# Transformer block: conditioned RMSNorm, rotary multi-query attention, gated SiLU MLP

A Trainium2 kernel in raw Bass, and a series of changes to it. Each change is traced through the code, then its result is given.

The kernel splits most float32 matmul operands into a rounded high part and a low remainder and sums products of the parts on the tensor engine. A loop of eight passes, one per batch, runs on four engines. Tensor projects, transposes and scores, scalar evacuates banks and takes exponentials, vector rotates, reduces and normalises, and gpsimd forms low parts and spreads the row maxima into `q_t`. After the loop come the output projection, the second norm and the gated MLP, each over two halves of the tokens. Weight chunks stream through the six-slot ring `w_s`; scalar cuts each chunk into `w_h` and gpsimd forms `w_l`. All order between engines comes from counting semaphores, with two-bank PSUM rings guarded by `a_full`/`a_free`, `v_full`/`v_free` and `s_full`/`s_free`.

## The inputs

The reference program's inputs, by name, type and shape:

~~~text
x: float32 [8, 128, 256]
pos_BxS: int32 [8, 128]
cond_2048: float32 [8, 256]
L0_cond_ln1_w: float32 [256]
L0_cond_ln1_tw: float32 [256, 256]
L0_cond_ln2_w: float32 [256]
L0_cond_ln2_tw: float32 [256, 256]
L0_cond_Wq: float32 [256, 256]
L0_cond_Wk: float32 [32, 256]
L0_cond_Wv: float32 [32, 256]
L0_cond_Wo: float32 [256, 256]
L0_cond_Wg: float32 [1024, 256]
L0_cond_Wu: float32 [1024, 256]
L0_cond_Wd: float32 [256, 1024]
~~~

## The kernel

This version passes the check below.

~~~python
from contextlib import ExitStack
import numpy as np
import concourse.bass as bass
from concourse import mybir
F32 = mybir.dt.float32
F32R = mybir.dt.float32r
I32 = mybir.dt.int32
ALU = mybir.AluOpType
ACT = mybir.ActivationFunctionType
AX = mybir.AxisListType
P = 128
B, S, D = 8, 128, 256
HEADS, HD = 8, 32
INTER = 1024
EPS = 1e-6
ROPE_BASE = 10000.0
T = B * S
KT = D // P
QKV = HEADS * HD + 2 * HD
NR = HEADS + 1
HALF = HD // 2
PAIRS = B // 2
HT = T // 2
HB = B // 2
IT = INTER // P
WIDE = 512
SCALE = float(np.float32(1.0) / np.sqrt(np.float32(HD)))
TWO_PI = 2.0 * np.pi
def _cut(x, bits):
    e = np.floor(np.log2(x)) - (bits - 1)
    return float(np.floor(x / 2.0 ** e) * 2.0 ** e)
PI_1 = _cut(TWO_PI, 9)
PI_2 = _cut(TWO_PI - PI_1, 9)
PI_3 = float(np.float32(TWO_PI - PI_1 - PI_2))
ROUND = 1.5 * 2.0 ** 23
COARSE = 256.0
PI_LOW = float(np.nextafter(np.float32(np.pi), np.float32(0)))
C_COND, C_LN1, C_LN2, C_FREQ = 0, KT * B, KT * B + KT, KT * B + 2 * KT
C_SMALL = C_FREQ + HALF
C_IDENT, C_MASK, C_SEL = 0, P, P + HEADS
C_CONST = C_SEL + 2 * P
CHUNKS = 1 + 3 * (IT // 2)
W_RING = 6
WARM_UPS = (9, 3, 2)
STACK = 3
KD = STACK * HD
QK_RING = 4
TAB_STEPS = 13
POOL_WEIGHTS = (1, 2, 1, 1, 1, 1, 0, 0)
SIN_TABLE = "trig_and_small"
MROWS = 2 * 2 * HEADS
assert KD + MROWS == P
def block_program(nc, smalls, pos, x_t, tw1, tw2, wqkv, weights, consts, out_t):
    with ExitStack() as ctx:
        def sb(name, shape, dt=F32):
            return ctx.enter_context(nc.sbuf_tensor(name, shape, dt))
        def sem(name):
            return ctx.enter_context(nc.semaphore(name))
        small = sb("small", [P, C_SMALL])
        pos_i = sb("pos_i", [P, B], I32)
        const = sb("const", [P, C_CONST])
        x = sb("x", [P, KT, T])
        tw1_s = sb("tw1_s", [P, KT, D])
        tw2_s = sb("tw2_s", [P, KT, D])
        wqkv_s, wqkv_h, wqkv_l = (sb("wqkv_" + n, [P, KT, QKV], d) for n, d in (("s", F32), ("h", F32R), ("l", F32R)))
        w_s = sb("w_s", [P, W_RING, WIDE])
        w_h = sb("w_h", [P, CHUNKS, WIDE], F32R)
        w_l = sb("w_l", [P, CHUNKS, WIDE], F32R)
        ones = sb("ones", [P, P])
        eps = sb("eps", [P, 1])
        gain1 = sb("gain1", [P, KT, B])
        gain2 = sb("gain2", [P, KT, B])
        norm = sb("norm", [P, KT, HT])
        norm_h = sb("norm_h", [P, KT, T], F32R)
        norm_l = sb("norm_l", [P, KT, T], F32R)
        square = sb("square", [P, KT, HT])
        angle = sb("angle", [P, B, HALF])
        turns = sb("turns", [P, B, HALF])
        wrap = sb("wrap", [P, 2, B, HALF])
        trig = sb("trig", [P, 3, B, HALF])
        rms_ln = sb("rms_ln", [P, B])
        rstd1 = sb("rstd1", [P, B])
        by_cos = sb("by_cos", [P, NR, HD])
        by_sin = sb("by_sin", [P, NR, HD])
        turned = sb("turned", [P, 2, NR, HD])
        parts = sb("parts", [P, 2, NR, STACK, HD], F32R)
        v = sb("v", [P, B, HD])
        q_t = sb("q_t", [P, QK_RING, HEADS, S], F32R)
        k_t = sb("k_t", [P, QK_RING, S], F32R)
        top = sb("top", [P, 2, 2, HEADS])
        top_parts = sb("top_parts", [P, 2, 2, 2, HEADS], F32R)
        top_t = sb("top_t", [P, 2, S])
        prob = sb("prob", [P, 2, HEADS, S])
        sum_ln = sb("sum_ln", [P, KT * S])
        sum_inv = sb("sum_inv", [P, 2, KT * S])
        ctx_n = sb("ctx_n", [P, 2, KT, S])
        ctx_h = sb("ctx_h", [P, KT, T], F32R)
        ctx_l = sb("ctx_l", [P, KT, T], F32R)
        rstd2 = sb("rstd2", [P, HT])
        gate = sb("gate", [P, 2, WIDE])
        act = sb("act", [P, 2, WIDE])
        act_h = sb("act_h", [P, 3, WIDE], F32R)
        act_l = sb("act_l", [P, 3, WIDE], F32R)
        def bank(name):
            return ctx.enter_context(nc.psum_tensor(name, [P, WIDE], F32))
        a_ring = [bank(f"a_ring{i}") for i in range(2)]
        v_ring = [bank(f"v_ring{i}") for i in range(2)]
        s_ring = [bank(f"s_ring{i}") for i in range(2)]
        qkv_bank = bank("qkv_bank")
        pv_bank = bank("pv_bank")
        ld_small, ld_pos, ld_tw1, ld_tw2 = sem("ld_small"), sem("ld_pos"), sem("ld_tw1"), sem("ld_tw2")
        ld_x = [sem(f"ld_x{i}") for i in range(PAIRS)]
        ld_wqkv, ld_const = sem("ld_wqkv"), sem("ld_const")
        ld_w = [sem(f"ld_w{i}") for i in range(W_RING)]
        ones_ready, eps_ready, sel_ready = sem("ones_ready"), sem("eps_ready"), sem("sel_ready")
        scale1_done, scale2_done, gain1_ready, gain2_ready = sem("scale1_done"), sem("scale2_done"), sem("gain1_ready"), sem("gain2_ready")
        tab_step = sem("tab_step")
        trig_ready, table_ready = sem("trig_ready"), sem("table_ready")
        sq_ready, ss_done, ln1_ready, rstd1_ready = sem("sq_ready"), sem("ss_done"), sem("ln1_ready"), sem("rstd1_ready")
        xg_ready, xh_ready, xl_ready = sem("xg_ready"), sem("xh_ready"), sem("xl_ready")
        xg_late_ready, xl_late_ready = sem("xg_late_ready"), sem("xl_late_ready")
        wqkvh_ready, wqkvl_ready = sem("wqkvh_ready"), sem("wqkvl_ready")
        wh_ready, wl_ready = sem("wh_ready"), sem("wl_ready")
        qkv_done, qkv_read = sem("qkv_done"), sem("qkv_read")
        rope_step = sem("rope_step")
        turned_ready, hi_ready, lo_ready = sem("turned_ready"), sem("hi_ready"), sem("lo_ready")
        a_full, a_free = sem("a_full"), sem("a_free")
        v_full, v_free = sem("v_full"), sem("v_free")
        top_hi, top_ready, rows_ready, top_t_ready = sem("top_hi"), sem("top_ready"), sem("rows_ready"), sem("top_t_ready")
        s_full, s_free = sem("s_full"), sem("s_free")
        pv_done, sumln_ready, suminv_ready, ctxn_ready, ctxh_ready, ctxl_ready = (
            sem("pv_done"), sem("sumln_ready"), sem("suminv_ready"), sem("ctxn_ready"), sem("ctxh_ready"), sem("ctxl_ready"))
        wo1_done, x2_ready = sem("wo1_done"), sem("x2_ready")
        sq2_ready, xg2_ready, rstd2_ready = sem("sq2_ready"), sem("xg2_ready"), sem("rstd2_ready")
        h2_ready, h2h_ready, h2l_ready = sem("h2_ready"), sem("h2h_ready"), sem("h2l_ready")
        acth_ready, actl_ready = sem("acth_ready"), sem("actl_ready")
        down_done = sem("down_done")
        down0_done = sem("down0_done")
        y_ready, stored = sem("y_ready"), sem("stored")
        ident = const[:, C_IDENT:C_IDENT + P]
        def toks(b, n=1):
            return slice(b * S, (b + n) * S)
        def half(h):
            return slice(h * HT, (h + 1) * HT)
        def gate_chunk(i):
            return 1 + 3 * (i // 2)
        def qkv_of(b):
            return {1: s_ring[1], 2: s_ring[0]}.get(b, qkv_bank)
        def pv_of(b):
            return qkv_bank if b >= B - 3 and b % 2 else pv_bank
        A_ORDER, V_ORDER = [], []
        for s in range(B):
            A_ORDER += [("k", s), ("q", s, 0), ("q", s, 1)]
            if s % 2 == 0 and s >= 2:
                A_ORDER.append(("top", s // 2 - 1))
            V_ORDER += [("s1", s, 0), ("s1", s, 1)]
        A_ORDER += [("top", PAIRS - 1), ("ss", 0)]
        V_ORDER += [("wo", 0, 0), ("wo", 0, 1)]
        for h in range(2):
            for i in range(IT):
                A_ORDER.append(("g", h, i))
                V_ORDER.append(("u", h, i))
                if h == 0 and i == 4:
                    A_ORDER.append(("ss", 1))
        A_AT = {k: n for n, k in enumerate(A_ORDER)}
        V_AT = {k: n for n, k in enumerate(V_ORDER)}
        y_parts = [(0, half(0)), (1, half(0)), (0, half(1)), (1, toks(HB, 2)), (1, toks(HB + 2, 2))]
        block = ctx.enter_context(nc.Block())
        @block.sync
        def _(sp):
            sp.dma_start(small[:, :], smalls).then_inc(ld_small, 16)
            sp.dma_start(tw1_s[:, :, :], tw1.rearrange("(k p) n -> p k n", p=P)).then_inc(ld_tw1, 16)
            xd = x_t.rearrange("(k p) n -> p k n", p=P)
            for p in range(PAIRS):
                sp.dma_start(x[:, :, toks(2 * p, 2)], xd[:, :, toks(2 * p, 2)]).then_inc(ld_x[p], 16)
                if p == 0:
                    sp.dma_start(wqkv_s[:, :, :], wqkv.rearrange("(k p) n -> p k n", p=P)).then_inc(ld_wqkv, 16)
            sp.dma_start(const[:, :], consts).then_inc(ld_const, 16)
            sp.dma_start(tw2_s[:, :, :], tw2.rearrange("(k p) n -> p k n", p=P)).then_inc(ld_tw2, 16)
            for n in range(CHUNKS):
                if n >= W_RING:
                    sp.wait_ge(wl_ready, n - W_RING + 1)
                sp.dma_start(w_s[:, n % W_RING, :], weights[:, n, :]).then_inc(ld_w[n % W_RING], 16)
            od = out_t.rearrange("(k p) n -> p k n", p=P)
            for n, (m, cols) in enumerate(y_parts):
                sp.wait_ge(y_ready, n + 1)
                sp.dma_start(od[:, m, cols], x[:, m, cols]).then_inc(stored, 16)
            sp.wait_ge(stored, 16 * len(y_parts))
        @block.tensor
        def _(pe):
            def a_slot(key):
                n = A_AT[key]
                if n >= 2:
                    pe.wait_ge(a_free, n - 1)
                return a_ring[n % 2]
            def v_slot(key):
                n = V_AT[key]
                if n >= 2:
                    pe.wait_ge(v_free, n - 1)
                return v_ring[n % 2]
            def three_pass(dst, pairs, first=True, last=True):
                terms = [t for wh, wl, xh, xl in pairs for t in ((wh, xh), (wh, xl), (wl, xh))]
                for n, (w, d) in enumerate(terms):
                    mm = pe.matmul(dst, w, d, start=first and n == 0, stop=last and n == len(terms) - 1)
                return mm
            def scales(tw, ld, dst, done):
                pe.wait_ge(ld, 16)
                for m in range(KT):
                    for k in range(KT):
                        mm = pe.matmul(dst[:, m * B:(m + 1) * B], tw[:, k, m * P:(m + 1) * P],
                                       small[:, C_COND + k * B:C_COND + (k + 1) * B], start=k == 0, stop=k == KT - 1)
                mm.then_inc(done, 1)
            def project(b):
                pe.wait_ge(xh_ready, b // 2 + 1)
                if b < 2:
                    pe.wait_ge(xl_ready, 1)
                else:
                    pe.wait_ge(xl_late_ready, b // 2)
                if b >= 3:
                    pe.wait_ge(qkv_read, 1 if b == 3 else b)
                dst = qkv_of(b)[:, 0:QKV]
                terms = [t for k in range(KT) for t in (
                    (norm_h[:, k, toks(b)], wqkv_h[:, k, :]), (norm_l[:, k, toks(b)], wqkv_h[:, k, :]),
                    (norm_h[:, k, toks(b)], wqkv_l[:, k, :]))]
                for n, (w, d) in enumerate(terms):
                    mm = pe.matmul(dst, w, d, start=n == 0, stop=n == len(terms) - 1)
                mm.then_inc(qkv_done, 1)
            def turn_key(b):
                pe.wait_ge(hi_ready, 2 * (b + 1))
                pe.wait_ge(lo_ready, 2 * (b + 1))
                dst = a_slot(("k", b))
                pe.transpose(dst[0:KD, 0:S], parts[:, b % 2, HEADS, :, :].rearrange("p a d -> p (a d)").bitcast(F32),
                             ident).then_inc(a_full, 1)
            def turn_queries(b, g):
                dst = a_slot(("q", b, g))
                for j in range(4):
                    mm = pe.transpose(dst[0:KD, j * S:(j + 1) * S],
                                      parts[:, b % 2, 4 * g + j, :, :].rearrange("p a d -> p (a d)").bitcast(F32), ident)
                mm.then_inc(a_full, 1)
            def scores(b, g):
                pe.wait_ge(a_free, A_AT[("q", b, g)] + 1)
                dst = v_slot(("s1", b, g))
                for j in range(4):
                    mm = pe.matmul(dst[:, j * S:(j + 1) * S], q_t[0:KD, b % QK_RING, 4 * g + j, :], k_t[0:KD, b % QK_RING, :],
                                   start=True, stop=True)
                mm.then_inc(v_full, 1)
            def turn_top(p):
                pe.wait_ge(top_ready, p + 1)
                dst = a_slot(("top", p))
                pe.matmul(dst[KD:P, 0:S], top_parts[:, p % 2, :, :, :].rearrange("p a b h -> p (a b h)").bitcast(F32),
                          ident, start=True, stop=True, tile_position=(0, KD)).then_inc(a_full, 1)
            def scores_t(b, g):
                pe.wait_ge(rows_ready, 2 * b + g + 1)
                n = 2 * b + g
                if n >= 2:
                    pe.wait_ge(s_free, n - 1)
                elif n == 0:
                    pe.wait_ge(qkv_read, 3)
                dst = s_ring[n % 2][:, :]
                heads = slice(4 * g, 4 * g + 4)
                pe.matmul(dst, k_t[:, b % QK_RING, :], q_t[:, b % QK_RING, heads, :].rearrange("p h t -> p (h t)"),
                          start=True, stop=True).then_inc(s_full, 1)
            def values(b):
                pe.wait_ge(s_free, 2 * b + 2)
                if b == B - 3:
                    pe.wait_ge(qkv_read, B)
                elif b >= 1:
                    pe.wait_ge(ctxn_ready, b if b < B - 3 else b - 1)
                for n, w in enumerate((v[:, b, :], ones[:, 0:HD])):
                    for t in range(KT):
                        for j in range(4):
                            at = n * KT * S + t * S
                            mm = pe.matmul(pv_of(b)[HD * j:HD * (j + 1), at:at + S], w, prob[:, b % 2, 4 * t + j, :],
                                           start=True, stop=True, tile_position=(0, HD * j))
                mm.then_inc(pv_done, 1)
            def out_project(h, m):
                pe.wait_ge(wl_ready, 1)
                pe.wait_ge(ctxh_ready, HB * (h + 1))
                pe.wait_ge(ctxl_ready, HB * (h + 1))
                dst = pv_of(B - 2 + m) if h else v_slot(("wo", h, m))
                cols = [slice(k * D + m * P, k * D + (m + 1) * P) for k in range(KT)]
                three_pass(dst[:, :], [(w_h[:, 0, cols[k]], w_l[:, 0, cols[k]], ctx_h[:, k, half(h)], ctx_l[:, k, half(h)])
                                       for k in range(KT)]).then_inc(wo1_done if h else v_full, 1)
            def sum_squares(h):
                dst = a_slot(("ss", h))
                for k in range(KT):
                    pe.wait_ge(sq2_ready, KT * h + k + 1)
                    mm = pe.matmul(dst[:, :], ones[:, :], square[:, k, :], start=k == 0, stop=k == KT - 1)
                mm.then_inc(a_full, 1)
            def gate_up(h, i):
                if i == 0:
                    pe.wait_ge(h2h_ready, KT * (h + 1))
                    pe.wait_ge(h2l_ready, KT * (h + 1))
                pe.wait_ge(wl_ready, gate_chunk(i) + 2)
                for slot, key, n, full in ((a_slot, "g", gate_chunk(i), a_full), (v_slot, "u", gate_chunk(i) + 1, v_full)):
                    dst = slot((key, h, i))
                    cols = [slice(k * 2 * P + i % 2 * P, k * 2 * P + i % 2 * P + P) for k in range(KT)]
                    three_pass(dst[:, :], [(w_h[:, n, cols[k]], w_l[:, n, cols[k]], norm_h[:, k, half(h)], norm_l[:, k, half(h)])
                                           for k in range(KT)]).then_inc(full, 1)
            def down(h, i):
                n = h * IT + i
                chunk = gate_chunk(i) + 2
                pe.wait_ge(wl_ready, chunk + 1)
                pe.wait_ge(actl_ready, n + 1)
                if i == 0 and h == 0:
                    pe.wait_ge(s_free, 2 * B)
                if i == 0 and h == 1:
                    pe.wait_ge(y_ready, KT)
                for m in range(KT):
                    r = slice(i % 2 * D + m * P, i % 2 * D + (m + 1) * P)
                    mm = three_pass(s_ring[m][:, :], [(w_h[:, chunk, r], w_l[:, chunk, r], act_h[:, n % 3, :], act_l[:, n % 3, :])],
                                    first=i == 0, last=i == IT - 1)
                    if m == 0 and i == IT - 1:
                        mm.then_inc(down0_done, 1)
                mm.then_inc(down_done, 1)
            def warm_up(n):
                for _ in range(n):
                    pe.matmul(s_ring[0][:, 0:P], ones[:, :], ones[:, :], start=True, stop=True)
            def first_squares(p):
                pe.wait_ge(sq_ready, p + 1)
                for b in range(2):
                    for k in range(KT):
                        mm = pe.matmul(pv_bank[:, 2 * p + b:2 * p + b + 1], square[:, k, toks(2 * (p % 2) + b)], ones[:, 0:1],
                                       start=k == 0, stop=k == KT - 1)
                mm.then_inc(ss_done, 1)
            pe.wait_ge(ones_ready, 1)
            warm_up(WARM_UPS[0])
            pe.wait_ge(ld_small, 16)
            scales(tw1_s, ld_tw1, v_ring[0], scale1_done)
            first_squares(0)
            warm_up(WARM_UPS[1])
            pe.wait_ge(wqkvh_ready, 1)
            pe.wait_ge(wqkvl_ready, 1)
            project(0)
            project(1)
            scales(tw2_s, ld_tw2, v_ring[1], scale2_done)
            first_squares(1)
            warm_up(WARM_UPS[2])
            pe.wait_ge(ld_const, 16)
            for s in range(B):
                turn_key(s)
                turn_queries(s, 0)
                if s == 3:
                    pe.wait_ge(sel_ready, QK_RING // 2)
                if s >= 3:
                    scores_t(s - 3, 0)
                turn_queries(s, 1)
                if s >= 3:
                    scores_t(s - 3, 1)
                if s % 2 == 0 and s >= 2:
                    turn_top(s // 2 - 1)
                if s == 0:
                    project(2)
                    first_squares(2)
                    pe.wait_ge(gain1_ready, KT)
                    pe.wait_ge(gain2_ready, KT)
                if s == 2:
                    first_squares(3)
                scores(s, 0)
                if 1 <= s < B - 2:
                    project(s + 2)
                if s == 3:
                    pe.wait_ge(ln1_ready, PAIRS)
                if s >= B - 2:
                    scores(s, 1)
                if s >= 3:
                    values(s - 3)
                if s < B - 2:
                    scores(s, 1)
            out_project(0, 0)
            turn_top(PAIRS - 1)
            scores_t(B - 3, 0)
            out_project(0, 1)
            scores_t(B - 3, 1)
            scores_t(B - 2, 0)
            sum_squares(0)
            values(B - 3)
            scores_t(B - 2, 1)
            scores_t(B - 1, 0)
            values(B - 2)
            scores_t(B - 1, 1)
            gate_up(0, 0)
            values(B - 1)
            gate_up(0, 1)
            out_project(1, 0)
            out_project(1, 1)
            for h in range(2):
                for i in range(IT):
                    if h == 1 or i >= 2:
                        gate_up(h, i)
                    if i >= 2:
                        down(h, i - 2)
                    if h == 0 and i == 4:
                        sum_squares(1)
                down(h, IT - 2)
                down(h, IT - 1)
        @block.scalar
        def _(act_e):
            act_e.dma_start(pos_i[:, :], pos).then_inc(ld_pos, 16)
            def copy(dst, src):
                return nc.scalar.activation(dst, src, ACT.Copy)
            def cut_x(p):
                if p < 2:
                    act_e.wait_ge(xg_ready, p + 1)
                else:
                    act_e.wait_ge(xg_late_ready, p - 1)
                copy(norm_h[:, :, toks(2 * p, 2)], norm[:, :, toks(2 * (p % 2), 2)]).then_inc(xh_ready, 1)
            def square_x(p):
                act_e.wait_ge(ld_x[p], 16)
                if p >= 2:
                    act_e.wait_ge(ss_done, p - 1)
                nc.scalar.activation(square[:, :, toks(2 * (p % 2), 2)], x[:, :, toks(2 * p, 2)], ACT.Square).then_inc(sq_ready, 1)
            def cut_weight(n):
                act_e.wait_ge(ld_w[n % W_RING], 16 * (n // W_RING + 1))
                copy(w_h[:, n, :], w_s[:, n % W_RING, :]).then_inc(wh_ready, 1)
            def take(key):
                n = A_AT[key]
                act_e.wait_ge(a_full, n + 1)
                return a_ring[n % 2]
            def take_key(b):
                if b >= QK_RING:
                    act_e.wait_ge(s_full, 2 * (b - QK_RING) + 2)
                src = take(("k", b))
                copy(k_t[0:KD, b % QK_RING, :], src[0:KD, 0:S]).then_inc(a_free, 1)
            def take_queries(b, g):
                src = take(("q", b, g))
                copy(q_t[0:KD, b % QK_RING, 4 * g:4 * g + 4, :],
                     src[0:KD, :].rearrange("p (h t) -> p h t", h=4)).then_inc(a_free, 1)
            def take_top(p):
                src = take(("top", p))
                if p >= 2:
                    act_e.wait_ge(rows_ready, 4 * (p - 1))
                copy(top_t[KD:P, p % 2, :], src[KD:P, 0:S]).then_inc(a_free, 1)
            def exps(b, g):
                if b >= 2 and g == 0:
                    act_e.wait_ge(pv_done, b - 1)
                n = 2 * b + g
                act_e.wait_ge(s_full, n + 1)
                nc.scalar.activation(prob[:, b % 2, 4 * g:4 * g + 4, :], s_ring[n % 2][:, :].rearrange("p (h t) -> p h t", h=4),
                                     ACT.Exp, scale=SCALE).then_inc(s_free, 1)
            def invert_sums(b):
                act_e.wait_ge(pv_done, b + 1)
                if b >= 1:
                    act_e.wait_ge(suminv_ready, b)
                nc.scalar.activation(sum_ln[:, :], pv_of(b)[:, KT * S:2 * KT * S], ACT.Ln).then_inc(sumln_ready, 1)
                act_e.wait_ge(sumln_ready, b + 1)
                if b >= 2:
                    act_e.wait_ge(ctxn_ready, b - 1)
                nc.scalar.activation(sum_inv[:, b % 2, :], sum_ln[:, :], ACT.Exp, scale=-1.0).then_inc(suminv_ready, 1)
            def cut_ctx(b):
                act_e.wait_ge(ctxn_ready, b + 1)
                copy(ctx_h[:, :, toks(b)], ctx_n[:, b % 2, :, :]).then_inc(ctxh_ready, 1)
            def square_x2(h, m):
                if h:
                    act_e.wait_ge(a_full, A_AT[("ss", 0)] + 1)
                    act_e.wait_ge(x2_ready, m + 1)
                else:
                    act_e.wait_ge(ss_done, PAIRS)
                    act_e.wait_ge(v_free, V_AT[("wo", 0, m)] + 1)
                nc.scalar.activation(square[:, m, :], x[:, m, half(h)], ACT.Square).then_inc(sq2_ready, 1)
            def root2(h):
                src = take(("ss", h))
                if h:
                    act_e.wait_ge(h2_ready, KT * h)
                nc.scalar.activation(rstd2[:, :], src[:, :], ACT.Ln, scale=1.0 / D, bias=eps[:, 0:1]).then_inc(a_free, 1)
                act_e.wait_ge(a_free, A_AT[("ss", h)] + 1)
                nc.scalar.activation(rstd2[:, :], rstd2[:, :], ACT.Exp, scale=-0.5).then_inc(rstd2_ready, 1)
            def cut_h2(h):
                for k in range(KT):
                    act_e.wait_ge(h2_ready, KT * h + k + 1)
                    copy(norm_h[:, k, half(h)], norm[:, k, :]).then_inc(h2h_ready, 1)
            def silu(h, i):
                n = h * IT + i
                src = take(("g", h, i))
                if n >= 2:
                    act_e.wait_ge(v_free, V_AT[("u",) + divmod(n - 2, IT)] + 1)
                nc.scalar.activation(gate[:, n % 2, :], src[:, :], ACT.Silu).then_inc(a_free, 1)
            def root1(p):
                act_e.wait_ge(ss_done, p + 1)
                r = slice(2 * p, 2 * p + 2)
                nc.scalar.activation(rms_ln[:, r], pv_bank[:, r], ACT.Ln, scale=1.0 / D, bias=eps[:, 0:1]).then_inc(ln1_ready, 1)
                act_e.wait_ge(ln1_ready, p + 1)
                nc.scalar.activation(rstd1[:, r], rms_ln[:, r], ACT.Exp, scale=-0.5).then_inc(rstd1_ready, 1)
            def cut_weights(n):
                for i in range(n):
                    if chunk[0] < CHUNKS:
                        cut_weight(chunk[0])
                        chunk[0] += 1
            act_e.wait_ge(eps_ready, 1)
            nc.scalar.preload_act_table_set(SIN_TABLE)
            square_x(0)
            act_e.wait_ge(ld_wqkv, 16)
            copy(wqkv_h[:, :, :], wqkv_s[:, :, :]).then_inc(wqkvh_ready, 1)
            cut_x(0)
            act_e.wait_ge(tab_step, TAB_STEPS)
            nc.scalar.activation(trig[:, 0:2, :, :], wrap[:, :, :, :], ACT.Sin).then_inc(trig_ready, 1)
            nc.scalar.activation(trig[:, 2, :, :], wrap[:, 0, :, :], ACT.Sin, scale=-1.0).then_inc(trig_ready, 1)
            nc.scalar.preload_act_table_set("natural_log_exp_and_others")
            root1(0)
            square_x(1)
            cut_x(1)
            root1(1)
            square_x(2)
            chunk = [0]
            cut_weights(1)
            for s in range(B):
                if s >= 4:
                    invert_sums(s - 4)
                take_key(s)
                take_queries(s, 0)
                if s >= 3:
                    exps(s - 3, 0)
                take_queries(s, 1)
                if s % 2 == 0 and s >= 2:
                    take_top(s // 2 - 1)
                if s >= 3:
                    exps(s - 3, 1)
                if s >= 4:
                    cut_ctx(s - 4)
                if s == 0:
                    root1(2)
                    cut_x(2)
                if s == 1:
                    square_x(3)
                    cut_x(3)
                    act_e.wait_ge(ld_const, 16)
                    for r in range(0, QK_RING, 2):
                        copy(k_t[KD:P, r:r + 2, :], const[KD:P, C_SEL:C_SEL + 2 * P].rearrange("p (b n) -> p b n", b=2)).then_inc(sel_ready, 1)
                if s == 2:
                    root1(3)
                cut_weights(2 if s else 1)
            take_top(PAIRS - 1)
            invert_sums(B - 4)
            exps(B - 3, 0)
            square_x2(0, 0)
            exps(B - 3, 1)
            square_x2(0, 1)
            exps(B - 2, 0)
            cut_ctx(B - 4)
            root2(0)
            invert_sums(B - 3)
            exps(B - 2, 1)
            cut_h2(0)
            exps(B - 1, 0)
            cut_ctx(B - 3)
            invert_sums(B - 2)
            exps(B - 1, 1)
            cut_ctx(B - 2)
            invert_sums(B - 1)
            cut_ctx(B - 1)
            assert chunk[0] == CHUNKS
            for h in range(2):
                for i in range(IT):
                    silu(h, i)
                    if h == 0 and i == 2:
                        square_x2(1, 0)
                        square_x2(1, 1)
                    if h == 0 and i == 4:
                        root2(1)
                        cut_h2(1)
        @block.vector
        def _(dve):
            ve = nc.vector
            table = [0]
            def tab(ins):
                table[0] += 1
                ins.then_inc(tab_step, 1)
                dve.wait_ge(tab_step, table[0])
            def count_turns(count_scale):
                tab(ve.tensor_scalar(turns[:, :, :], angle[:, :, :], count_scale, ROUND, ALU.mult, ALU.add))
                tab(ve.tensor_scalar(turns[:, :, :], turns[:, :, :], -ROUND, None, ALU.add))
            def take_turns(unit):
                for part in (PI_1, PI_2, PI_3):
                    tab(ve.scalar_tensor_tensor(out=angle[:, :, :], in0=turns[:, :, :], scalar=-part * unit,
                                                in1=angle[:, :, :], op0=ALU.mult, op1=ALU.add))
            def gain(scale, c_ln, dst, done, ready):
                dve.wait_ge(done, 1)
                for k in range(KT):
                    ve.tensor_scalar(dst[:, k, :], scale[:, k * B:(k + 1) * B], 1.0, small[:, c_ln + k:c_ln + k + 1],
                                     ALU.add, ALU.mult).then_inc(ready, 1)
            def gain_x(p):
                r = toks(2 * p, 2)
                dve.wait_ge(ld_x[p], 16)
                dve.wait_ge(gain1_ready, KT)
                ve.tensor_tensor(norm[:, :, toks(2 * (p % 2), 2)].rearrange("p k (b t) -> p k b t", b=2),
                                 x[:, :, r].rearrange("p k (b t) -> p k b t", b=2),
                                 gain1[:, :, 2 * p:2 * p + 2].unsqueeze(3).to_broadcast([P, KT, 2, S]),
                                 ALU.mult).then_inc(xg_ready, 1)
            def rest_x(p):
                r = toks(2 * p, 2)
                dve.wait_ge(xh_ready, p + 1)
                ve.tensor_tensor(norm_l[:, :, r], norm[:, :, toks(2 * (p % 2), 2)], norm_h[:, :, r].bitcast(F32), ALU.subtract).then_inc(xl_ready, 1)
            def rotate(b):
                s = b % 2
                dve.wait_ge(qkv_done, b + 1)
                if b >= 2:
                    dve.wait_ge(a_full, A_AT[("q", b - 2, 1)] + 1)
                bank_b = qkv_of(b)
                src = bank_b[:, 0:NR * HD].rearrange("p (h a d) -> p h a d", h=NR, a=2)
                if b == 0:
                    dve.wait_ge(trig_ready, 2)
                ve.tensor_tensor(by_cos[:, :, :].rearrange("p h (a d) -> p h a d", a=2), src,
                                 trig[:, 1, b, :].unsqueeze(1).unsqueeze(1).to_broadcast([P, NR, 2, HALF]),
                                 ALU.mult).then_inc(rope_step, 1)
                dve.wait_ge(rstd1_ready, b // 2 + 1)
                for a, sine in ((0, 2), (1, 0)):
                    ve.scalar_tensor_tensor(out=by_sin[:, :, :].rearrange("p h (a d) -> p h a d", a=2)[:, :, a, :], in0=src[:, :, 1 - a, :],
                                            scalar=rstd1[:, b:b + 1], in1=trig[:, sine, b, :].unsqueeze(1).to_broadcast([P, NR, HALF]),
                                            op0=ALU.mult, op1=ALU.mult).then_inc(rope_step, 1)
                ve.tensor_scalar(v[:, b, :], bank_b[:, NR * HD:QKV], rstd1[:, b:b + 1], None, ALU.mult).then_inc(qkv_read, 1)
                dve.wait_ge(rope_step, 3 * (b + 1))
                ve.scalar_tensor_tensor(out=turned[:, s, :, :], in0=by_cos[:, :, :], scalar=rstd1[:, b:b + 1], in1=by_sin[:, :, :],
                                        op0=ALU.mult, op1=ALU.add).then_inc(turned_ready, 1)
                dve.wait_ge(turned_ready, b + 1)
                ve.tensor_copy(parts[:, s, HEADS, 0:2, :],
                               turned[:, s, HEADS, :].unsqueeze(1).to_broadcast([P, 2, HD])).then_inc(hi_ready, 1)
                ve.tensor_copy(parts[:, s, 0:HEADS, 0:STACK:2, :],
                               turned[:, s, 0:HEADS, :].unsqueeze(2).to_broadcast([P, HEADS, 2, HD])).then_inc(hi_ready, 1)
                for n, (heads, lo) in enumerate(((slice(HEADS, NR), 2), (slice(0, HEADS), 1))):
                    dve.wait_ge(hi_ready, 2 * b + n + 1)
                    ve.tensor_tensor(parts[:, s, heads, lo, :], turned[:, s, heads, :],
                                     parts[:, s, heads, 0, :].bitcast(F32), ALU.subtract).then_inc(lo_ready, 1)
            def maxima(b, g):
                n = V_AT[("s1", b, g)]
                dve.wait_ge(v_full, n + 1)
                if g == 0 and b >= 4:
                    dve.wait_ge(top_ready, b // 2 - 1)
                ve.tensor_reduce(top[:, b // 2 % 2, b % 2, 4 * g:4 * g + 4],
                                 v_ring[n % 2][:, :].rearrange("p (h k) -> p h k", h=4), AX.X, ALU.max).then_inc(v_free, 1)
            def cut_top(p):
                dve.wait_ge(v_free, V_AT[("s1", 2 * p + 1, 1)] + 1)
                if p >= 2:
                    dve.wait_ge(a_full, A_AT[("top", p - 2)] + 1)
                ve.tensor_copy(top_parts[:, p % 2, 0, :, :], top[:, p % 2, :, :]).then_inc(top_hi, 1)
                dve.wait_ge(top_hi, p + 1)
                ve.tensor_tensor(top_parts[:, p % 2, 1, :, :], top[:, p % 2, :, :],
                                 top_parts[:, p % 2, 0, :, :].bitcast(F32), ALU.subtract).then_inc(top_ready, 1)
            def norm_ctx(b):
                dve.wait_ge(suminv_ready, b + 1)
                if b >= 2:
                    dve.wait_ge(ctxh_ready, b - 1)
                    dve.wait_ge(ctxl_ready, b - 1)
                ve.tensor_tensor(ctx_n[:, b % 2, :, :].rearrange("p k t -> p (k t)"), pv_of(b)[:, 0:KT * S],
                                 sum_inv[:, b % 2, :], ALU.mult).then_inc(ctxn_ready, 1)
            def residual1(h, m):
                if h:
                    dve.wait_ge(wo1_done, m + 1)
                    src, done = pv_of(B - 2 + m), x2_ready
                else:
                    n = V_AT[("wo", 0, m)]
                    dve.wait_ge(v_full, n + 1)
                    src, done = v_ring[n % 2], v_free
                ve.tensor_tensor(x[:, m, half(h)], src[:, :], x[:, m, half(h)], ALU.add).then_inc(done, 1)
            def scale_h2(h):
                dve.wait_ge(rstd2_ready, h + 1)
                for k in range(KT):
                    dve.wait_ge(xg2_ready, KT * h + k + 1)
                    ve.tensor_tensor(norm[:, k, :], norm[:, k, :], rstd2[:, :], ALU.mult).then_inc(h2_ready, 1)
            def rest_h2(h):
                for k in range(KT):
                    dve.wait_ge(h2h_ready, KT * h + k + 1)
                    ve.tensor_tensor(norm_l[:, k, half(h)], norm[:, k, :], norm_h[:, k, half(h)].bitcast(F32),
                                     ALU.subtract).then_inc(h2l_ready, 1)
            def activate(h, i):
                n = h * IT + i
                at = V_AT[("u", h, i)]
                dve.wait_ge(v_full, at + 1)
                dve.wait_ge(a_free, A_AT[("g", h, i)] + 1)
                if n >= 3:
                    dve.wait_ge(down_done, n - 2)
                ve.tensor_tensor(act[:, n % 2, :], v_ring[at % 2][:, :], gate[:, n % 2, :], ALU.mult).then_inc(v_free, 1)
                dve.wait_ge(v_free, at + 1)
                ve.tensor_copy(act_h[:, n % 3, :], act[:, n % 2, :]).then_inc(acth_ready, 1)
                dve.wait_ge(acth_ready, n + 1)
                ve.tensor_tensor(act_l[:, n % 3, :], act[:, n % 2, :], act_h[:, n % 3, :].bitcast(F32),
                                 ALU.subtract).then_inc(actl_ready, 1)
            def residual2(h):
                for m, cols in y_parts[:KT] if h == 0 else y_parts[KT:]:
                    if m == 0:
                        dve.wait_ge(down0_done, h + 1)
                    else:
                        dve.wait_ge(down_done, IT * (h + 1))
                    ve.tensor_tensor(x[:, m, cols], s_ring[m][:, cols.start - h * HT:cols.stop - h * HT], x[:, m, cols],
                                     ALU.add).then_inc(y_ready, 1)
            ve.memset(eps[:, :], EPS).then_inc(eps_ready, 1)
            dve.wait_ge(ld_pos, 16)
            dve.wait_ge(ld_small, 16)
            tab(ve.tensor_tensor(angle[:, :, :], pos_i[:, :].unsqueeze(2).to_broadcast([P, B, HALF]),
                                 small[:, C_FREQ:C_FREQ + HALF].unsqueeze(1).to_broadcast([P, B, HALF]), ALU.mult))
            count_turns(1.0 / (TWO_PI * COARSE))
            take_turns(COARSE)
            count_turns(1.0 / TWO_PI)
            take_turns(1.0)
            gain(v_ring[0], C_LN1, gain1, scale1_done, gain1_ready)
            gain_x(0)
            ve.tensor_scalar(turns[:, :, :], angle[:, :, :], float(np.pi / 2), -TWO_PI, ALU.is_gt, ALU.mult).then_inc(table_ready, 1)
            tab(ve.tensor_scalar(wrap[:, 0, :, :], angle[:, :, :], PI_LOW, -PI_LOW, ALU.min, ALU.max))
            dve.wait_ge(table_ready, 1)
            ve.scalar_tensor_tensor(out=angle[:, :, :], in0=angle[:, :, :], scalar=float(np.pi / 2), in1=turns[:, :, :],
                                    op0=ALU.add, op1=ALU.add).then_inc(table_ready, 1)
            dve.wait_ge(table_ready, 2)
            tab(ve.tensor_scalar(wrap[:, 1, :, :], angle[:, :, :], PI_LOW, -PI_LOW, ALU.min, ALU.max))
            assert table[0] == TAB_STEPS
            rest_x(0)
            gain_x(1)
            rotate(0)
            gain(v_ring[1], C_LN2, gain2, scale2_done, gain2_ready)
            for s in range(B):
                if s >= 4:
                    norm_ctx(s - 4)
                if s + 1 < B:
                    rotate(s + 1)
                maxima(s, 0)
                maxima(s, 1)
                if s % 2:
                    cut_top(s // 2)
            norm_ctx(B - 4)
            residual1(0, 0)
            residual1(0, 1)
            scale_h2(0)
            norm_ctx(B - 3)
            rest_h2(0)
            norm_ctx(B - 2)
            norm_ctx(B - 1)
            for h in range(2):
                for i in range(IT):
                    activate(h, i)
                    if h == 0 and i == 1:
                        residual1(1, 0)
                        residual1(1, 1)
                    if h == 0 and i == 4:
                        scale_h2(1)
                        rest_h2(1)
                residual2(h)
        @block.gpsimd
        def _(pool):
            gp = nc.gpsimd
            gp.memset(ones[:, :], 1.0).then_inc(ones_ready, 1)
            def rest_weight(n):
                pool.wait_ge(wh_ready, n + 1)
                gp.tensor_tensor(w_l[:, n, :], w_s[:, n % W_RING, :], w_h[:, n, :].bitcast(F32), ALU.subtract).then_inc(wl_ready, 1)
            def gain_x(p):
                r = toks(2 * p, 2)
                pool.wait_ge(ld_x[p], 16)
                pool.wait_ge(gain1_ready, KT)
                pool.wait_ge(xh_ready, p - 1)
                if p == 2:
                    pool.wait_ge(xl_ready, 1)
                else:
                    pool.wait_ge(xl_late_ready, 1)
                gp.tensor_tensor(norm[:, :, toks(2 * (p % 2), 2)].rearrange("p k (b t) -> p k b t", b=2),
                                 x[:, :, r].rearrange("p k (b t) -> p k b t", b=2),
                                 gain1[:, :, 2 * p:2 * p + 2].unsqueeze(3).to_broadcast([P, KT, 2, S]),
                                 ALU.mult).then_inc(xg_late_ready, 1)
            def rest_x(p):
                r = toks(2 * p, 2)
                pool.wait_ge(xh_ready, p + 1)
                gp.tensor_tensor(norm_l[:, :, r], norm[:, :, toks(2 * (p % 2), 2)], norm_h[:, :, r].bitcast(F32), ALU.subtract).then_inc(xl_late_ready, 1)
            def spread_top(b, last):
                p = b // 2
                pool.wait_ge(*last)
                pool.wait_ge(a_free, A_AT[("top", p)] + 1)
                if b >= QK_RING:
                    pool.wait_ge(s_full, 2 * (b - QK_RING) + 2)
                for g in range(2):
                    heads = slice(4 * g, 4 * g + 4)
                    gp.tensor_tensor(q_t[KD:P, b % QK_RING, heads, :], top_t[KD:P, p % 2, :].unsqueeze(1).to_broadcast([MROWS, 4, S]),
                                     const[KD:P, C_MASK + 4 * g:C_MASK + 4 * g + 4].unsqueeze(2).to_broadcast([MROWS, 4, S]),
                                     ALU.mult).then_inc(rows_ready, 1)
                pool.wait_ge(rows_ready, 2 * b + 2)
            def rest_ctx(b):
                pool.wait_ge(ctxh_ready, b + 1)
                gp.tensor_tensor(ctx_l[:, :, toks(b)], ctx_n[:, b % 2, :, :], ctx_h[:, :, toks(b)].bitcast(F32),
                                 ALU.subtract).then_inc(ctxl_ready, 1)
            def gain_x2(h):
                if h:
                    pool.wait_ge(h2l_ready, KT)
                for k in range(KT):
                    if h:
                        pool.wait_ge(x2_ready, k + 1)
                    else:
                        pool.wait_ge(v_free, V_AT[("wo", 0, k)] + 1)
                    gp.tensor_tensor(norm[:, k, :].rearrange("p (b t) -> p b t", b=HB), x[:, k, half(h)].rearrange("p (b t) -> p b t", b=HB),
                                     gain2[:, k, HB * h:HB * (h + 1)].unsqueeze(2).to_broadcast([P, HB, S]),
                                     ALU.mult).then_inc(xg2_ready, 1)
            pool.wait_ge(wqkvh_ready, 1)
            gp.tensor_tensor(wqkv_l[:, :, :], wqkv_s[:, :, :], wqkv_h[:, :, :].bitcast(F32), ALU.subtract).then_inc(wqkvl_ready, 1)
            gain_x(2)
            rest_x(1)
            gain_x(3)
            rest_weight(0)
            chunk = 1
            for s in range(B):
                if s < 2:
                    rest_x(s + 2)
                if s == 2:
                    pool.wait_ge(ld_const, 16)
                if s >= 2:
                    spread_top(s - 2, last)
                if s >= 4:
                    rest_ctx(s - 4)
                    last = (ctxl_ready, s - 3)
                for _ in range(POOL_WEIGHTS[s]):
                    rest_weight(chunk)
                    chunk += 1
                    last = (wl_ready, chunk)
            spread_top(B - 2, last)
            pool.wait_ge(gain2_ready, KT)
            gain_x2(0)
            spread_top(B - 1, (xg2_ready, KT))
            for b in range(B - 4, B):
                rest_ctx(b)
            for n in range(chunk, CHUNKS):
                rest_weight(n)
            gain_x2(1)
def kernel(x, pos_BxS, cond_2048, L0_cond_ln1_w, L0_cond_ln1_tw, L0_cond_ln2_w, L0_cond_ln2_tw,
           L0_cond_Wq, L0_cond_Wk, L0_cond_Wv, L0_cond_Wo, L0_cond_Wg, L0_cond_Wu, L0_cond_Wd):
    import concourse.bacc as _bacc
    from concourse import mybir as _mybir
    from concourse.bass_utils import run_bass_kernel_spmd as _run
    def rows(a):
        a = np.asarray(a)
        return a.reshape(KT, P, -1).transpose(1, 0, 2).reshape(P, -1)
    def turned(a):
        return np.ascontiguousarray(np.asarray(a).T)
    freq = (np.float32(1.0) / np.float32(ROPE_BASE) ** (np.arange(0, HD, 2, dtype=np.float32) / np.float32(HD))).astype(np.float32)
    const = np.zeros((P, C_CONST), np.float32)
    const[:, C_IDENT:C_IDENT + P] = np.eye(P, dtype=np.float32)
    for r in range(MROWS):
        const[KD + r, C_MASK + r % HEADS] = -1.0
        b = r // HEADS % 2
        const[KD + r, C_SEL + b * P:C_SEL + (b + 1) * P] = 1.0
    w_gate, w_up, w_down = rows(turned(L0_cond_Wg)), rows(turned(L0_cond_Wu)), np.asarray(L0_cond_Wd).T
    chunks = [rows(turned(L0_cond_Wo))]
    for c in range(IT // 2):
        for w in (w_gate, w_up):
            chunks.append(w.reshape(P, KT, INTER)[:, :, 2 * P * c:2 * P * (c + 1)].reshape(P, WIDE))
        chunks.append(w_down[2 * P * c:2 * P * (c + 1)].reshape(2, P, D).transpose(1, 0, 2).reshape(P, WIDE))
    arrays = {
        "smalls": np.concatenate([rows(turned(cond_2048)), rows(np.asarray(L0_cond_ln1_w)[:, None]),
                                  rows(np.asarray(L0_cond_ln2_w)[:, None]), np.broadcast_to(freq, (P, HALF))], axis=1),
        "pos": turned(pos_BxS),
        "x_t": turned(np.asarray(x).reshape(T, D)),
        "tw1": turned(L0_cond_ln1_tw),
        "tw2": turned(L0_cond_ln2_tw),
        "wqkv": np.concatenate([turned(L0_cond_Wq), turned(L0_cond_Wk), turned(L0_cond_Wv)], axis=1),
        "weights": np.stack(chunks, axis=1),
        "consts": const,
    }
    nc = _bacc.Bacc("TRN2", target_bir_lowering=False, num_devices=1)
    feeds, args = {}, []
    for name, a in arrays.items():
        a = np.ascontiguousarray(a)
        feeds[f"in_{name}"] = a
        args.append(nc.dram_tensor(f"in_{name}", a.shape, _mybir.dt.from_np(a.dtype), kind="ExternalInput").ap())
    out = nc.dram_tensor("out_t", (D, T), _mybir.dt.float32, kind="ExternalOutput").ap()
    block_program(nc, *args, out)
    r = _run(nc, [feeds], core_ids=[0])
    return np.ascontiguousarray(np.asarray(r.results[0]["out_t"]).T).reshape(B, S, D)
~~~

## The check

Each version is built for the chip and then run in the instruction-level simulator with its race detector on. The run must end, and the outputs must be finite and agree with the reference within bounds. A version can fail by a data race (a PSUM bank conflict among them), a semaphore race, a deadlock, NaN or inf, wrong values, a read of memory that it has not written, or a refusal by the build. The simulator fills memory that was never written with NaN and refuses most reads of bytes that still belong to an earlier tile.

## Change 1, to the kernel above

This one passes the check and is taken as given; a later change starts from it.

~~~diff
--- before.py
+++ after.py
@@ -46,7 +46,8 @@
 KD = STACK * HD
 QK_RING = 4
 TAB_STEPS = 13
-POOL_WEIGHTS = (1, 2, 1, 1, 1, 1, 0, 0)
+ACT_WEIGHTS = (1, 2, 2, 2, 1, 0, 0, 0)
+POOL_WEIGHTS = (1, 1, 1, 1, 1, 0, 0, 0)
 SIN_TABLE = "trig_and_small"
 MROWS = 2 * 2 * HEADS
 assert KD + MROWS == P
@@ -124,6 +125,7 @@
         qkv_done, qkv_read = sem("qkv_done"), sem("qkv_read")
         rope_step = sem("rope_step")
         turned_ready, hi_ready, lo_ready = sem("turned_ready"), sem("hi_ready"), sem("lo_ready")
+        lo0_ready = sem("lo0_ready")
         a_full, a_free = sem("a_full"), sem("a_free")
         v_full, v_free = sem("v_full"), sem("v_free")
         top_hi, top_ready, rows_ready, top_t_ready = sem("top_hi"), sem("top_ready"), sem("rows_ready"), sem("top_t_ready")
@@ -227,7 +229,10 @@
                 mm.then_inc(qkv_done, 1)
             def turn_key(b):
                 pe.wait_ge(hi_ready, 2 * (b + 1))
-                pe.wait_ge(lo_ready, 2 * (b + 1))
+                if b == 0:
+                    pe.wait_ge(lo0_ready, 2)
+                else:
+                    pe.wait_ge(lo_ready, 2 * b)
                 dst = a_slot(("k", b))
                 pe.transpose(dst[0:KD, 0:S], parts[:, b % 2, HEADS, :, :].rearrange("p a d -> p (a d)").bitcast(F32),
                              ident).then_inc(a_full, 1)
@@ -327,11 +332,11 @@
             warm_up(WARM_UPS[0])
             pe.wait_ge(ld_small, 16)
             scales(tw1_s, ld_tw1, v_ring[0], scale1_done)
-            first_squares(0)
             warm_up(WARM_UPS[1])
             pe.wait_ge(wqkvh_ready, 1)
             pe.wait_ge(wqkvl_ready, 1)
             project(0)
+            first_squares(0)
             project(1)
             scales(tw2_s, ld_tw2, v_ring[1], scale2_done)
             first_squares(1)
@@ -528,7 +533,7 @@
                         copy(k_t[KD:P, r:r + 2, :], const[KD:P, C_SEL:C_SEL + 2 * P].rearrange("p (b n) -> p b n", b=2)).then_inc(sel_ready, 1)
                 if s == 2:
                     root1(3)
-                cut_weights(2 if s else 1)
+                cut_weights(ACT_WEIGHTS[s])
             take_top(PAIRS - 1)
             invert_sums(B - 4)
             exps(B - 3, 0)
@@ -548,10 +553,11 @@
             cut_ctx(B - 2)
             invert_sums(B - 1)
             cut_ctx(B - 1)
-            assert chunk[0] == CHUNKS
             for h in range(2):
                 for i in range(IT):
                     silu(h, i)
+                    if h == 0:
+                        cut_weights(1)
                     if h == 0 and i == 2:
                         square_x2(1, 0)
                         square_x2(1, 1)
@@ -594,6 +600,8 @@
                 s = b % 2
                 dve.wait_ge(qkv_done, b + 1)
                 if b >= 2:
+                    if b >= 3:
+                        dve.wait_ge(lo_ready, 2 * (b - 2))
                     dve.wait_ge(a_full, A_AT[("q", b - 2, 1)] + 1)
                 bank_b = qkv_of(b)
                 src = bank_b[:, 0:NR * HD].rearrange("p (h a d) -> p h a d", h=NR, a=2)
@@ -616,10 +624,11 @@
                                turned[:, s, HEADS, :].unsqueeze(1).to_broadcast([P, 2, HD])).then_inc(hi_ready, 1)
                 ve.tensor_copy(parts[:, s, 0:HEADS, 0:STACK:2, :],
                                turned[:, s, 0:HEADS, :].unsqueeze(2).to_broadcast([P, HEADS, 2, HD])).then_inc(hi_ready, 1)
+            def rest_turned0():
                 for n, (heads, lo) in enumerate(((slice(HEADS, NR), 2), (slice(0, HEADS), 1))):
-                    dve.wait_ge(hi_ready, 2 * b + n + 1)
-                    ve.tensor_tensor(parts[:, s, heads, lo, :], turned[:, s, heads, :],
-                                     parts[:, s, heads, 0, :].bitcast(F32), ALU.subtract).then_inc(lo_ready, 1)
+                    dve.wait_ge(hi_ready, n + 1)
+                    ve.tensor_tensor(parts[:, 0, heads, lo, :], turned[:, 0, heads, :],
+                                     parts[:, 0, heads, 0, :].bitcast(F32), ALU.subtract).then_inc(lo0_ready, 1)
             def maxima(b, g):
                 n = V_AT[("s1", b, g)]
                 dve.wait_ge(v_full, n + 1)
@@ -704,6 +713,7 @@
             rest_x(0)
             gain_x(1)
             rotate(0)
+            rest_turned0()
             gain(v_ring[1], C_LN2, gain2, scale2_done, gain2_ready)
             for s in range(B):
                 if s >= 4:
@@ -756,6 +766,13 @@
                 r = toks(2 * p, 2)
                 pool.wait_ge(xh_ready, p + 1)
                 gp.tensor_tensor(norm_l[:, :, r], norm[:, :, toks(2 * (p % 2), 2)], norm_h[:, :, r].bitcast(F32), ALU.subtract).then_inc(xl_late_ready, 1)
+            def rest_turned(b):
+                if b >= 2:
+                    pool.wait_ge(a_full, A_AT[("q", b - 2, 1)] + 1)
+                for n, (heads, lo) in enumerate(((slice(HEADS, NR), 2), (slice(0, HEADS), 1))):
+                    pool.wait_ge(hi_ready, 2 * b + n + 1)
+                    gp.tensor_tensor(parts[:, b % 2, heads, lo, :], turned[:, b % 2, heads, :],
+                                     parts[:, b % 2, heads, 0, :].bitcast(F32), ALU.subtract).then_inc(lo_ready, 1)
             def spread_top(b, last):
                 p = b // 2
                 pool.wait_ge(*last)
@@ -791,12 +808,17 @@
             rest_weight(0)
             chunk = 1
             for s in range(B):
+                if s == 2:
+                    pool.wait_ge(ld_const, 16)
+                if s >= 2 and s % 2:
+                    spread_top(s - 2, last)
+                if s + 1 < B:
+                    rest_turned(s + 1)
+                    last = (lo_ready, 2 * (s + 1))
+                if s >= 2 and s % 2 == 0:
+                    spread_top(s - 2, last)
                 if s < 2:
                     rest_x(s + 2)
-                if s == 2:
-                    pool.wait_ge(ld_const, 16)
-                if s >= 2:
-                    spread_top(s - 2, last)
                 if s >= 4:
                     rest_ctx(s - 4)
                     last = (ctxl_ready, s - 3)
~~~

## Change 2, on top of change 1

~~~diff
--- before.py
+++ after.py
@@ -41,13 +41,13 @@
 C_CONST = C_SEL + 2 * P
 CHUNKS = 1 + 3 * (IT // 2)
 W_RING = 6
-WARM_UPS = (9, 3, 2)
+WARM_UPS = (9, 7, 2)
 STACK = 3
 KD = STACK * HD
 QK_RING = 4
 TAB_STEPS = 13
-ACT_WEIGHTS = (1, 2, 2, 2, 1, 0, 0, 0)
-POOL_WEIGHTS = (1, 1, 1, 1, 1, 0, 0, 0)
+ACT_WEIGHTS = (2, 1, 1, 0, 0, 1, 0, 2)
+POOL_WEIGHTS = (1, 1, 1, 0, 0, 0, 0, 1)
 SIN_TABLE = "trig_and_small"
 MROWS = 2 * 2 * HEADS
 assert KD + MROWS == P
@@ -332,11 +332,11 @@
             warm_up(WARM_UPS[0])
             pe.wait_ge(ld_small, 16)
             scales(tw1_s, ld_tw1, v_ring[0], scale1_done)
+            first_squares(0)
             warm_up(WARM_UPS[1])
             pe.wait_ge(wqkvh_ready, 1)
             pe.wait_ge(wqkvl_ready, 1)
             project(0)
-            first_squares(0)
             project(1)
             scales(tw2_s, ld_tw2, v_ring[1], scale2_done)
             first_squares(1)
@@ -378,11 +378,11 @@
             out_project(0, 1)
             scores_t(B - 3, 1)
             scores_t(B - 2, 0)
+            scores_t(B - 2, 1)
             sum_squares(0)
             values(B - 3)
-            scores_t(B - 2, 1)
+            values(B - 2)
             scores_t(B - 1, 0)
-            values(B - 2)
             scores_t(B - 1, 1)
             gate_up(0, 0)
             values(B - 1)
@@ -504,23 +504,26 @@
             root1(0)
             square_x(1)
             cut_x(1)
+            square_x(2)
             root1(1)
-            square_x(2)
             chunk = [0]
-            cut_weights(1)
             for s in range(B):
-                if s >= 4:
+                if 4 <= s < B - 1:
                     invert_sums(s - 4)
                 take_key(s)
                 take_queries(s, 0)
+                if s == B - 1:
+                    invert_sums(s - 4)
                 if s >= 3:
                     exps(s - 3, 0)
                 take_queries(s, 1)
                 if s % 2 == 0 and s >= 2:
                     take_top(s // 2 - 1)
+                if s == B - 1:
+                    cut_ctx(s - 4)
                 if s >= 3:
                     exps(s - 3, 1)
-                if s >= 4:
+                if 4 <= s < B - 1:
                     cut_ctx(s - 4)
                 if s == 0:
                     root1(2)
@@ -534,30 +537,30 @@
                 if s == 2:
                     root1(3)
                 cut_weights(ACT_WEIGHTS[s])
+            invert_sums(B - 4)
             take_top(PAIRS - 1)
-            invert_sums(B - 4)
             exps(B - 3, 0)
             square_x2(0, 0)
             exps(B - 3, 1)
             square_x2(0, 1)
             exps(B - 2, 0)
             cut_ctx(B - 4)
+            exps(B - 2, 1)
             root2(0)
             invert_sums(B - 3)
-            exps(B - 2, 1)
             cut_h2(0)
             exps(B - 1, 0)
+            exps(B - 1, 1)
             cut_ctx(B - 3)
             invert_sums(B - 2)
-            exps(B - 1, 1)
             cut_ctx(B - 2)
             invert_sums(B - 1)
             cut_ctx(B - 1)
             for h in range(2):
                 for i in range(IT):
                     silu(h, i)
-                    if h == 0:
-                        cut_weights(1)
+                    if h == 0 and i < 3:
+                        cut_weights(2)
                     if h == 0 and i == 2:
                         square_x2(1, 0)
                         square_x2(1, 1)
@@ -805,11 +808,13 @@
             gain_x(2)
             rest_x(1)
             gain_x(3)
-            rest_weight(0)
-            chunk = 1
+            chunk = 0
             for s in range(B):
                 if s == 2:
                     pool.wait_ge(ld_const, 16)
+                if s == B - 1:
+                    rest_ctx(s - 4)
+                    last = (ctxl_ready, s - 3)
                 if s >= 2 and s % 2:
                     spread_top(s - 2, last)
                 if s + 1 < B:
@@ -819,7 +824,7 @@
                     spread_top(s - 2, last)
                 if s < 2:
                     rest_x(s + 2)
-                if s >= 4:
+                if 4 <= s < B - 1:
                     rest_ctx(s - 4)
                     last = (ctxl_ready, s - 3)
                 for _ in range(POOL_WEIGHTS[s]):
@@ -830,9 +835,12 @@
             pool.wait_ge(gain2_ready, KT)
             gain_x2(0)
             spread_top(B - 1, (xg2_ready, KT))
-            for b in range(B - 4, B):
+            for b in range(B - 4, B - 1):
                 rest_ctx(b)
-            for n in range(chunk, CHUNKS):
+            for n in range(chunk, chunk + 2):
+                rest_weight(n)
+            rest_ctx(B - 1)
+            for n in range(chunk + 2, CHUNKS):
                 rest_weight(n)
             gain_x2(1)
 def kernel(x, pos_BxS, cond_2048, L0_cond_ln1_w, L0_cond_ln1_tw, L0_cond_ln2_w, L0_cond_ln2_tw,
~~~

This change respreads the weight cuts over scalar and gpsimd, reorders the tail of the attention work, puts square_x(2) ahead of root1(1) and returns first_squares(0) before project(0). Two things are to be checked: whether first_squares(2) and root1(1) may touch pv_bank with no order between them, and whether the ld_w, wh_ready and wl_ready waits can all be met in the new orders.

`first_squares(2)` writes columns 4 and 5 of `pv_bank`, and `root1(1)` reads columns 2 and 3. With `square_x(2)` issued first, `sq_ready` >= 3 says nothing about that read. But tensor issues `first_squares(2)` behind `turn_queries(0, 1)`, entry 2 of `A_ORDER`, which waits for `a_free` >= 1. `take_key(0)` posts that, and scalar issues it behind `act_e.wait_ge(ln1_ready, p + 1)` with p = 1, the completion of the read. The two are ordered.

Scalar cuts chunks 0-1, 2, 3, 4 and 5-6 in passes 0, 1, 2, 5 and 7, then two after each of `silu(0, 0)` to `silu(0, 2)`. Gpsimd takes chunks 0 to 3 in passes 0, 1, 2 and 7, so each `wh_ready` count exists.

The load of chunk n >= 6 needs `wl_ready` >= n - 5. Chunks 6 to 9 need counts 1 to 4, posted by gpsimd's pass 7. Chunks 10 to 12 need chunks 4 to 6, cut in the loop and finished after `rest_ctx` calls fed by `cut_ctx`, all ahead of the first silu. `gate_up(0, 2)` needs only 6. Every wait is met.

Verdict: it passes the check.

Result: the version passed the check.

## Change 3, on top of change 2

~~~diff
--- before.py
+++ after.py
@@ -332,11 +332,11 @@
             warm_up(WARM_UPS[0])
             pe.wait_ge(ld_small, 16)
             scales(tw1_s, ld_tw1, v_ring[0], scale1_done)
-            first_squares(0)
             warm_up(WARM_UPS[1])
             pe.wait_ge(wqkvh_ready, 1)
             pe.wait_ge(wqkvl_ready, 1)
             project(0)
+            first_squares(0)
             project(1)
             scales(tw2_s, ld_tw2, v_ring[1], scale2_done)
             first_squares(1)
@@ -372,8 +372,8 @@
                     values(s - 3)
                 if s < B - 2:
                     scores(s, 1)
+            turn_top(PAIRS - 1)
             out_project(0, 0)
-            turn_top(PAIRS - 1)
             scores_t(B - 3, 0)
             out_project(0, 1)
             scores_t(B - 3, 1)
@@ -559,8 +559,8 @@
             for h in range(2):
                 for i in range(IT):
                     silu(h, i)
-                    if h == 0 and i < 3:
-                        cut_weights(2)
+                    if h == 0:
+                        cut_weights(1)
                     if h == 0 and i == 2:
                         square_x2(1, 0)
                         square_x2(1, 1)
~~~

This change issues first_squares(0) after project(0), moves turn_top(PAIRS - 1) ahead of out_project(0, 0), and cuts one weight chunk after each first-half silu instead of two after the first three. Two things are to be checked: whether turn_top gets top_ready and its a_ring slot without needing out_project(0, 0), and whether each wl_ready wait in gate_up and down is met by chunks cut after earlier silu calls.

`turn_top(PAIRS - 1)` has p = 3 and waits for `top_ready` >= 4. `cut_top(3)` posts it after `maxima(7, 1)`, which needs `scores(7, 1)`, issued in tensor's pass 7. The slot is entry 27 of `A_ORDER`, so `a_free` must reach 26, posted by `take_queries(7, 0)`. Neither needs `out_project(0, 0)`.

`ACT_WEIGHTS` sums to 7, so scalar enters the silu loop with chunks 0 to 6 cut. One cut per silu puts chunk 11 after `silu(0, 4)` and chunk 12 after `silu(0, 5)`. `gate_up(0, 6)` needs `wl_ready` >= 12, which chunk 11 supplies; `down(0, 6)` needs 13.

Between those two cuts scalar issues `root2(1)` and `cut_h2(1)`, which waits for `h2_ready` >= 3. Vector's `scale_h2(1)` would post that, but waits for `xg2_ready` >= 3 from `gain_x2(1)`. Gpsimd issues `gain_x2(1)` behind `rest_weight(12)`, which waits for `wh_ready` >= 13. That thirteenth count is the cut of chunk 12, queued on scalar behind `silu(0, 5)` and so behind `cut_h2(1)`. The circle is closed, and the kernel deadlocks.

Verdict: it deadlocks.

Result: the version deadlocked.

~~~text
DeadlockException: Deadlock detected!
simulate(): machine quiescent with 36 timeline(s) still parked — deadlock:
  core 0 I-1320: parked on SemWait { wait: SyncWait { sync_type: semaphore, id: 167, ant_name: Some("h2_ready"), wait_mode: sem_ge_imm, wait_value: Some(3), wait_reg: None }, receive_overhead_ns: 8 }
  core 0 I-1322: parked on DeviceAcquire { device: Engine { engine: Activation, component: WAIT_STAGE }, role: OTHER, parts: DeviceParts { mask: 65535, mode: 0 } }
  core 0 I-1324: parked on DeviceAcquire { device: Engine { engine: Activation, component: WAIT_STAGE }, role: OTHER, parts: DeviceParts { mask: 65535, mode: 0 } }
  core 0 I-1649: parked on SemWait { wait: SyncWait { sync_type: semaphore, id: 165, ant_name: Some("xg2_ready"), wait_mode: sem_ge_imm, wait_value: Some(3), wait_reg: None }, receive_overhead_ns: 7 }
[cut]
~~~

## Change 4, on top of change 2

~~~diff
--- before.py
+++ after.py
@@ -332,11 +332,11 @@
             warm_up(WARM_UPS[0])
             pe.wait_ge(ld_small, 16)
             scales(tw1_s, ld_tw1, v_ring[0], scale1_done)
-            first_squares(0)
             warm_up(WARM_UPS[1])
             pe.wait_ge(wqkvh_ready, 1)
             pe.wait_ge(wqkvl_ready, 1)
             project(0)
+            first_squares(0)
             project(1)
             scales(tw2_s, ld_tw2, v_ring[1], scale2_done)
             first_squares(1)
@@ -372,8 +372,8 @@
                     values(s - 3)
                 if s < B - 2:
                     scores(s, 1)
+            turn_top(PAIRS - 1)
             out_project(0, 0)
-            turn_top(PAIRS - 1)
             scores_t(B - 3, 0)
             out_project(0, 1)
             scores_t(B - 3, 1)
@@ -536,26 +536,27 @@
                         copy(k_t[KD:P, r:r + 2, :], const[KD:P, C_SEL:C_SEL + 2 * P].rearrange("p (b n) -> p b n", b=2)).then_inc(sel_ready, 1)
                 if s == 2:
                     root1(3)
-                cut_weights(ACT_WEIGHTS[s])
+                cut_weights(2 if s else 1)
+            take_top(PAIRS - 1)
             invert_sums(B - 4)
-            take_top(PAIRS - 1)
             exps(B - 3, 0)
             square_x2(0, 0)
             exps(B - 3, 1)
             square_x2(0, 1)
             exps(B - 2, 0)
             cut_ctx(B - 4)
-            exps(B - 2, 1)
             root2(0)
             invert_sums(B - 3)
+            exps(B - 2, 1)
             cut_h2(0)
             exps(B - 1, 0)
-            exps(B - 1, 1)
             cut_ctx(B - 3)
             invert_sums(B - 2)
+            exps(B - 1, 1)
             cut_ctx(B - 2)
             invert_sums(B - 1)
             cut_ctx(B - 1)
+            assert chunk[0] == CHUNKS
             for h in range(2):
                 for i in range(IT):
                     silu(h, i)
~~~

This change moves first_squares(0) and turn_top(PAIRS - 1) on the tensor engine, restores an earlier scalar tail order, and has scalar cut all weight chunks inside its batch loop. Two things are to be checked: whether root1(0) gets ss_done without project(0) needing later scalar work, and whether each ld_w wait in cut_weight is met by wl_ready counts that gpsimd posts without needing later scalar work.

`project(0)` waits for `wqkvh_ready`, `wqkvl_ready`, `xh_ready` and `xl_ready`, each at 1. Scalar's copy into `wqkv_h` and `cut_x(0)` post two of them ahead of `root1(0)`; gpsimd and vector derive the others from those. `first_squares(0)` behind it still posts `ss_done` for `root1(0)` without later scalar work.

`chunk` starts at 0 and `cut_weights(2 if s else 1)` cuts chunk 0 in pass 0, then two per pass, so scalar's pass 5 reaches chunk 9. Its load waits `sp.wait_ge(wl_ready, n - W_RING + 1)`, that is 4. `POOL_WEIGHTS` is (1, 1, 1, 0, 0, 0, 0, 1), so gpsimd has posted 3 after pass 2 and posts the fourth in pass 7.

Before pass 7 gpsimd meets `rest_turned(7)` in pass 6, which needs `hi_ready` >= 15. Batches 0 to 6 give 14; the next comes from `rotate(7)`. Vector's pass 6 puts `norm_ctx(2)` before it, waiting for `suminv_ready` >= 3. `invert_sums(2)` posts that in scalar's pass 6, behind `cut_weight(9)` in pass 5. Scalar waits for sync, sync for gpsimd, gpsimd for vector and vector for scalar: a deadlock.

Verdict: it deadlocks.

Result: the version deadlocked.

~~~text
DeadlockException: Deadlock detected!
simulate(): machine quiescent with 17 timeline(s) still parked — deadlock:
  Core 0: PL waits for DVE, DVE waits for ACT, ACT waits for SP, SP waits for PL.
  Core 0: PL is stuck at I-1837 (TensorTensor, kernel.py:778): hi_ready (Sem143) is 14 and must be >= 15. DVE I-1556 (TensorCopy, kernel.py:627) would add 1, but comes 8 instructions after I-1543, where DVE is stuck; 1 more instruction would add to it.
  Core 0: DVE is stuck at I-1543 (EventSemaphore, just before kernel.py:656): suminv_ready (Sem158) is 2 and must be >= 3. ACT I-11
~~~

## Change 5, to the kernel above

~~~diff
--- before.py
+++ after.py
@@ -41,7 +41,7 @@
 C_CONST = C_SEL + 2 * P
 CHUNKS = 1 + 3 * (IT // 2)
 W_RING = 6
-WARM_UPS = (9, 3, 2)
+WARM_UPS = (9, 7, 2)
 STACK = 3
 KD = STACK * HD
 QK_RING = 4
@@ -327,11 +327,11 @@
             warm_up(WARM_UPS[0])
             pe.wait_ge(ld_small, 16)
             scales(tw1_s, ld_tw1, v_ring[0], scale1_done)
-            first_squares(0)
             warm_up(WARM_UPS[1])
             pe.wait_ge(wqkvh_ready, 1)
             pe.wait_ge(wqkvl_ready, 1)
             project(0)
+            first_squares(0)
             project(1)
             scales(tw2_s, ld_tw2, v_ring[1], scale2_done)
             first_squares(1)
@@ -594,6 +594,8 @@
                 s = b % 2
                 dve.wait_ge(qkv_done, b + 1)
                 if b >= 2:
+                    if b >= 3:
+                        dve.wait_ge(lo_ready, 2 * (b - 2))
                     dve.wait_ge(a_full, A_AT[("q", b - 2, 1)] + 1)
                 bank_b = qkv_of(b)
                 src = bank_b[:, 0:NR * HD].rearrange("p (h a d) -> p h a d", h=NR, a=2)
~~~

This change issues first_squares(0) after project(0), raises the second warm-up count to seven, and adds a lo_ready wait to rotate from batch 3 on. Two things are to be checked: whether the count 2 * (b - 2) of lo_ready is always posted by vector work issued before that wait, and whether project(0) depends on nothing that scalar issues after root1(0).

`rotate` posts `lo_ready` twice per batch, from its two subtractions, and vector calls it in batch order: `rotate(0)` before the loop and `rotate(s + 1)` in pass s. When `rotate(b)` reaches the added wait, 2b posts have been issued ahead of it on the same queue, and it asks for 2 * (b - 2): 2 of 6 for b = 3, 10 of 14 for b = 7. The subtractions behind those posts wait only for `hi_ready`, which earlier vector copies post. The wait is always met by work ahead of it.

`project(0)` waits for `xh_ready` and `xl_ready` at 1, behind `wqkvh_ready` and `wqkvl_ready` at 1. Scalar posts `wqkvh_ready` and, through `cut_x(0)`, `xh_ready` before it issues `root1(0)`. Gpsimd's first subtraction gives `wqkvl_ready` and vector's `rest_x(0)` gives `xl_ready`, both from those posts.

`first_squares(0)` then needs only `sq_ready` >= 1 from `square_x(0)`, and releases `root1(0)`. The seven `warm_up` matmuls write `s_ring[0]`, which `project(2)` overwrites with `start=n == 0` before `rotate(2)` reads it.

Verdict: it passes the check.

Result: the version passed the check.
